# A change to a kernel

A Trainium2 kernel in Tile for eight cores. Each change is traced through the code before it is run; then its result is given, and at the end why.

## The inputs

From the reference program:

~~~python
kernel_name = 'mk_seq_preln_d1_jaxref_r4_d149d0'
~~~

The reference program's inputs, by name, type and shape, before any split over the cores:

~~~text
L0_attn_x: bfloat16 [4, 2048, 256]
L0_attn_in_proj_w: bfloat16 [4, 1024, 256]
L0_attn_conv_w: bfloat16 [4, 512, 4]
L0_attn_conv_b: bfloat16 [4, 512]
L0_attn_x_proj_w: bfloat16 [4, 48, 512]
L0_attn_dt_proj_w: bfloat16 [4, 512, 16]
L0_attn_dt_proj_b: bfloat16 [4, 512]
L0_attn_A_log: bfloat16 [4, 512, 16]
L0_attn_D_skip: bfloat16 [4, 512]
L0_attn_out_proj_w: bfloat16 [4, 256, 512]
L0_attn_ln_w: bfloat16 [4, 256]
L0_attn_ln_b: bfloat16 [4, 256]
L0_ffn_w_gate: bfloat16 [704, 256]
L0_ffn_w_up: bfloat16 [704, 256]
L0_ffn_w_down: bfloat16 [256, 704]
~~~

## The kernel

This version passes the check below. Parts that the changes do not touch are left out, as marked.

~~~python
import numpy as np
import concourse.bass as bass
import concourse.tile as tile
from concourse import mybir
from concourse.libnrt import PhysicalAddress, get_dma_mask_from_physical
F = mybir.dt.float32
BF = mybir.dt.bfloat16
I32 = mybir.dt.int32
AF = mybir.ActivationFunctionType
OP = mybir.AluOpType
AX = mybir.AxisListType
P, T, NL, NC, NS = 128, 512, 4, 4, 16
EPS = 1e-5
PRE = "L0_attn_"
def input_shard_spec():
    return {
        "L0_attn_x": (("core_a", "core_b"), None, None),
        "L0_attn_conv_w": (None, "hbm", None),
        "L0_attn_conv_b": (None, "hbm"),
        "L0_attn_x_proj_w": (None, None, "hbm"),
        "L0_attn_dt_proj_w": (None, "hbm", None),
        "L0_attn_dt_proj_b": (None, "hbm"),
# ... lines 23 to 28 left out
class K:
    def __init__(self, tc, ins, out):
        self.tc, self.nc, self.ins, self.out = tc, tc.nc, ins, out
        self.now = self.pet = self.poolt = 0.0
        self.g = -NU
    def a(self, n):
        return self.ins[PRE + n]
    def pe_use(self, us, ready=0.0):
        self.pet = max(self.pet, self.now, ready) + us
        return self.pet + 0.3
    def room(self, lim=1.2):
        yield
        while self.pet > self.now + lim:
            yield
    def until(self, t):
        yield
        while self.now < t:
            yield
def pair_send(k, dst, src, sem):
    n = 16
    for arm in k.tc.SwitchCoreId([mybir.EngineType.Pool], n=128):
        me = arm.pa.phys
        pd = me ^ 1
        pa = PhysicalAddress.from_phys(pd)
        mask = get_dma_mask_from_physical(me, pd)
        assert bin(mask).count("1") == n
        k.cc.remote_dma(dst, src(arm.logical % 2) if callable(src) else src, remote_sem=sem, pid=pa.pnc, routing_id=pa.rid, dma_engine_mask=mask)
    return n
def rstd_small(k, mv, nt, res, sm):
    nc = k.nc
    v = sm.tile([P, nt], F, name="ln_v")
    nc.vector.tensor_scalar(v[:], mv[:, :, 1], EPS, None, OP.add)
    w = sm.tile([P, nt], F, name="ln_w_")
    nc.vector.tensor_scalar(w[:], mv[:, :, 1], -0.5, -0.5 * EPS, OP.mult, OP.add)
    yield
    hi = sm.tile([P, nt], I32, name="ln_i")
    nc.vector.tensor_scalar(hi[:], v[:].bitcast(I32), 1, None, OP.logical_shift_right)
    yield
    r = sm.tile([P, nt], F, name="ln_r")
    nc.vector.tensor_scalar(r[:].bitcast(I32), hi[:], -1.0, float(0x5F3759DF), OP.mult, OP.add)
    k.now += 0.35
    for _ in range(3):
        yield
        q = sm.tile([P, nt], F, name="ln_q")
# ... lines 73 to 76 left out
        r2 = sm.tile([P, nt], F, name="ln_r")
# ... lines 78 to 80 left out
    nm = sm.tile([P, nt], F, name="ln_nm")
    nc.vector.scalar_tensor_tensor(nm[:], mv[:, :, 0], -1.0, r[:], OP.mult, OP.mult)
    res += [r, nm]
def ln_tokens(k, srcs, dsts, sm=None, split=False):
    nc, sm = k.nc, sm or k.sm
    nt = len(srcs)
    mv = sm.tile([P, nt, 2], F, name="ln_mv")
    st = sm.tile([P, nt, 6], F, name="ln_st")
# ... lines 89 to 99 left out
    yield from k.until(t)
    for j, (x, d) in enumerate(zip(srcs, dsts)):
        if split and j % 2:
            nc.vector.tensor_scalar(d, x, r[:, j : j + 1], nm[:, j : j + 1], OP.mult, OP.add)
        else:
            nc.scalar.activation(d, x, AF.Identity, bias=nm[:, j : j + 1], scale=r[:, j : j + 1])
    yield from k.until(t + 0.4 * nt + 0.3)
MAGIC = 1.5 * 2**22
def pause(n):
    for _ in range(n):
        yield
def quant(k, x, out, nb, B, np_=P):
    nc = k.nc
    V = nc.vector
    W = B.W
    n = nb * 16
    us = lambda f: setattr(k, "now", k.now + f * n / 960.0 + 0.1)
    b3 = lambda ap: ap.rearrange("p (b e) -> p b e", e=16)
    am = B.sm.tile([P, 44], F, name="q_am")[:np_, :nb]
    V.tensor_reduce(am, b3(x), AX.X, OP.max, apply_absolute_value=True)
    us(1)
    yield
    sc = B.sm.tile([P, 44], F, name="q_sc")[:np_, :nb]
    V.tensor_scalar(sc, am, (1.0 + 4e-7) / 6.0, 1e-12, OP.mult, OP.max)
    yield
    iv = B.sm.tile([P, 44], F, name="q_iv")[:np_, :nb]
    V.reciprocal(iv, sc)
    yield
    us(0.4)
    yield
    t, m = (z[:np_, :n] for z in B.tmp())
    W.tensor_tensor(b3(t), b3(x), iv.unsqueeze(2).to_broadcast([np_, nb, 16]), OP.mult)
    us(1)
    yield
    V.tensor_scalar(m.bitcast(I32), t.bitcast(I32), 0x7F800000, None, OP.bitwise_and)
    yield
    V.tensor_scalar(m, m, 1.0, MAGIC, OP.max, OP.mult)
    us(1)
    yield
    V.tensor_tensor(t, t, m, OP.add)
    us(1)
    yield
    V.tensor_tensor(t, t, m, OP.subtract)
    us(1)
    yield
    if len(out.shape) == 3:
        j = out.shape[1]
        sj = sc.rearrange("p (j b) -> p j b", j=j).unsqueeze(3).to_broadcast([np_, j, nb // j, 16])
        W.tensor_tensor(
            out.rearrange("p j (b e) -> p j b e", e=16), t.rearrange("p (j b e) -> p j b e", j=j, e=16), sj, OP.mult
        )
    else:
        W.tensor_tensor(b3(out), b3(t), sc.unsqueeze(2).to_broadcast([np_, nb, 16]), OP.mult)
    us(1)
    yield
def load_small(k):
    nc = k.nc
    casts = []
    def ld(name, shape, src, eng, swap=False):
        t = k.cp.tile(shape, BF, name=name + "_b")
        if swap:
            eng.dma_start(out=t[:, :, 0], in_=src[:, :, 0])
            eng.dma_start(out=t[0:64, :, 1], in_=src[64:128, :, 1])
            eng.dma_start(out=t[64:128, :, 1], in_=src[0:64, :, 1])
        else:
            eng.dma_start(out=t[:], in_=src)
        f = k.cp.tile(shape, F, name=name)
        casts.append(lambda: nc.gpsimd.tensor_copy(f[:], t[:]))
        return f
    with nc.allow_non_contiguous_dma(reason="small parameter loads"):
        k.convw = ld("convw", [P, NL, 2, 4], k.a("conv_w").rearrange("l (b p) k -> p l b k", p=P), nc.scalar)
        k.cbr = k.cp.tile([P, 256], BF, name="cbr")
        for lo, hi, so in ((0, 128, 0), (128, 192, 192), (192, 256, 128)):
            nc.scalar.dma_start(out=k.cbr[0:97:32, lo:hi], in_=k.a("conv_b")[:, so : so + hi - lo])
        k.ones = k.cp.tile([P, T], BF, name="ones")
        nc.vector.memset(k.ones[:], 1.0)
        k.dtb = ld("dtb", [P, NL, 2], k.a("dt_proj_b").rearrange("l (b p) -> p l b", p=P), nc.gpsimd, True)
        k.alog = ld("alog", [P, NL, 2, NS], k.a("A_log").rearrange("l (b p) n -> p l b n", p=P), nc.scalar, True)
        k.dsk = ld("dsk", [P, NL, 2], k.a("D_skip").rearrange("l (b p) -> p l b", p=P), nc.gpsimd, True)
        k.lnw = ld("lnw", [P, NL, 2], k.a("ln_w").rearrange("l (b p) -> p l b", p=P), nc.gpsimd)
        k.lnb = ld("lnb", [P, NL, 2], k.a("ln_b").rearrange("l (b p) -> p l b", p=P), nc.gpsimd)
        for n in ("lnw", "lnb"):
            t = k.cp.tile([P, 256], BF, name=n + "3")
            nc.gpsimd.dma_start(out=t[:], in_=k.a(n[:2] + "_" + n[2:])[NL - 1, :].unsqueeze(0).to_broadcast([P, 256]))
            setattr(k, n + "3", t)
    return casts
def make_A(k):
    nc = k.nc
    V = nc.vector
    n = NL * 2 * NS
    fl = lambda t: t[:].rearrange("p l b n -> p (l b n)")
    v = fl(k.alog)
    LOG2E = 1.4426950408889634
    L_HI = 0.693145751953125
    L_LO = 1.42860682030941723212e-6
    M0 = 1.5 * 2**23
    kf2 = k.fs.tile([P, 704], F, name="q_t")
# ... lines 197 to 200 left out
    r2 = k.fs.tile([P, 704], F, name="q_m")
# ... lines 202 to 214 left out
    k.A = k.cp.tile([P, NL, 2, NS], F, name="A_neg")
    V.tensor_tensor(fl(k.A), p, ki.bitcast(F), OP.mult)
def weight_loads(k, l):
    nc = k.nc
    st = k.wst
    inw, ow = k.a("in_proj_w"), k.a("out_proj_w")
    half = k.half
    wi_n = k.lp.tile([P, 4, 256], BF, name="wi_n")
    for g in range(2):
        nc.sync.dma_start(
            out=wi_n[:, 2 * g : 2 * g + 2, :],
            in_=inw[l, bass.ds(half * 256 + g * 512, 256), :].rearrange("(b p) m -> p b m", p=P),
        )
    wo_n = k.lp.tile([P, 2, 512], BF, name="wo_n")
    nc.sync.dma_start(out=wo_n[:, :, 0:256], in_=ow[l, :, bass.ds(half * 256, 256)].rearrange("(b p) i -> p b i", p=P))
    nc.sync.dma_start(out=wo_n[:, :, 256:512], in_=ow[l, :, bass.ds(256 - half * 256, 256)].rearrange("(b p) i -> p b i", p=P))
    xp_n = st.tile([48, 256], BF, name="xp_n")
    for lo, hi, so in ((0, 128, 0), (128, 192, 192), (192, 256, 128)):
        nc.sync.dma_start(out=xp_n[:, lo:hi], in_=k.a("x_proj_w")[l][:, so : so + hi - lo])
    dw_n = st.tile([P, 2, 16], BF, name="dw_n")
    dws = k.a("dt_proj_w")[l].rearrange("(b p) r -> p b r", p=P)
    nc.sync.dma_start(out=dw_n[:, 0], in_=dws[:, 0])
    nc.sync.dma_start(out=dw_n[0:64, 1], in_=dws[64:128, 1])
    nc.sync.dma_start(out=dw_n[64:128, 1], in_=dws[0:64, 1])
    k.stage[l] = (wi_n, wo_n, xp_n, dw_n)
def layer_weights(k, l):
    nc = k.nc
    w = k.W[l] = {}
    wp = k.wp
    wi_n, wo_n, xp_n, dw_n = k.stage.pop(l)
    w["wi"] = wp.tile([P, 2, 512], F, name="wi", bufs=1)
    for m in range(2):
        ps = k.pm.tile([P, 512], BF, name="mm")
        for b in range(4):
            nc.tensor.transpose(ps[:, b * P : (b + 1) * P], wi_n[:, b, m * P : (m + 1) * P], k.idb[:])
        yield
        nc.scalar.copy(w["wi"][:, m, :], ps[:])
    w["xp"] = wp.tile([P, 2, 48], F, name="xp", bufs=1)
    ps = k.pm.tile([P, 512], BF, name="mm")
# ... lines 254 to 259 left out
    for lo, hi, f in ((0, 16, 0.5), (16, 32, 0.25), (32, 48, 0.5)):
        nc.scalar.mul(w["xp"][:, :, lo:hi], pv[:, :, lo:hi], f)
    w["dw"] = wp.tile([16, 256], F, name="dw", bufs=1)
    nc.scalar.copy(w["dw"][:], ps[:16, 128:384])
    yield
    w["cw"] = wp.tile([P, 2, 4, P], F, name="cw", bufs=1)
    for b in range(2):
        for j in range(4):
            cw = w["cw"][:, b, j, :]
            if l == 0:
                nc.vector.tensor_scalar(cw, k.idf[:], k.convw[:, l, b, j : j + 1], None, OP.mult)
            else:
                nc.scalar.activation(cw, k.idf[:], AF.Copy, scale=k.convw[:, l, b, j : j + 1])
                if j % 2:
                    yield
    w["D"] = wp.tile([P, 2, P], F, name="dD")
# ... lines 276 to 279 left out
def out_weights(k, l):
    nc = k.nc
    w = k.W[l]
    wo_n = w["wo_n"]
    w["wo"] = k.wp.tile([P, 4, 256], F, name="wo", bufs=1)
    for g in range(2):
        ps = k.pm.tile([P, 512], BF, name="mm")
        for kk in range(2):
            kb = 2 * g + kk
            for ob in range(2):
                nc.tensor.transpose(
                    ps[:, kk * 256 + ob * P : kk * 256 + ob * P + P], wo_n[:, ob, kb * P : (kb + 1) * P], k.idb[:]
                )
        yield from k.until(k.pe_use(0.4))
        nc.scalar.mul(w["wo"][:, 2 * g : 2 * g + 2, :].rearrange("p a b -> p (a b)"), ps[:], 0.5)
    yield
def stage_ln0(k, c):
    nc = k.nc
    xb = k.lp.tile([P, 4, 256], BF, name="xbot")
    nc.sync.dma_start(out=xb[:], in_=k.a("x")[0, c * T : (c + 1) * T, :].rearrange("(j p) m -> p j m", p=P))
    if c:
        yield from k.until(k.now + 3.0)
    xh = k.hp.tile([P, 4, 256], F, name="xhat")
    yield from ln_tokens(k, [xb[:, j, :] for j in range(4)], [xh[:, j, :] for j in range(4)], split=c == 0)
    xT = k.xp.tile([P, 2, T], F, name="xT")
    k.xT[0, c] = xT
    for m in range(2):
        ps = k.pm.tile([P, T], F, name="mm")
        for j in range(4):
            nc.tensor.transpose(ps[:, j * P : (j + 1) * P], xh[:, j, m * P : (m + 1) * P], k.idf[:])
        yield from k.until(k.pe_use(0.6))
        if c == 0 and m == 0:
            nc.vector.tensor_copy(xT[:, m, :], ps[:])
        else:
            nc.scalar.copy(xT[:, m, :], ps[:])
    yield
def halves(ap):
    return ap.rearrange("p (h t) -> p h t", h=2)
def stage_A(k, l, c):
    nc = k.nc
    w, xT = k.W[l], k.xT[l, c]
    xs = k.xs
    if c == 0:
        nc.gpsimd.memset(xs[:, :, 0:3], 0.0)
    else:
        nc.gpsimd.tensor_copy(xs[:, :, 0:3], xs[:, :, T : T + 3])
    zs = k.ap.tile([P, 2, 2, 256], F, name="zs", bufs=3)
    xc = k.ap.tile([P, 2, T], F, name="xc")
    def proj(b):
        ps = k.pm.tile([P, T], F, name="mm")
        for m in range(2):
            nc.tensor.matmul(ps[:], w["wi"][:, m, b * P : (b + 1) * P], xT[:, m, :], start=m == 0, stop=m == 1)
        return ps
    def conv(out):
        ps = [k.pm.tile([P, T], F, name="mm") for _ in range(2)]
        for b in range(2):
            lr = slice(32 * l, 32 * l + 1)
            nc.tensor.matmul(
                ps[b][:], k.cbr[lr, b * P : (b + 1) * P], k.ones[lr, :], start=True, stop=False, tile_position=(32 * l, 0)
            )
        for j in range(4):
            if j:
                yield from k.room(1.0)
            k.pe_use(1.15)
            for b in range(2):
                for r in (0, 64):
                    cc = r if b == 0 else 64 - r
                    nc.tensor.matmul(
                        ps[b][cc : cc + 64],
                        w["cw"][r : r + 64, b, j, r : r + 64],
                        xs[r : r + 64, b, j : j + T],
                        start=False,
                        stop=j == 3,
                        tile_position=(r, cc),
                    )
        out += ps
    def tanh(dst, ps):
        nc.scalar.activation(dst, halves(ps[:]), AF.Tanh, scale=0.5)
    def gate(dst, ps):
        nc.vector.scalar_tensor_tensor(dst, dst, 1.0, halves(ps[:]), OP.add, OP.mult)
    def gate2(dst, ps):
        gate(dst, ps)
        k.now += 0.6
    p0 = proj(0)
    t0 = k.pe_use(2.1)
    yield from k.room()
    p1 = proj(1)
    t1 = k.pe_use(2.1)
    yield from k.until(t0)
    nc.scalar.copy(xs[:, 0, 3 : T + 3], p0[:])
    yield from k.until(t1)
    nc.scalar.copy(xs[:, 1, 3 : T + 3], p1[:])
    def z_first():
        yield from k.room()
        p2 = proj(2)
        t2 = k.pe_use(2.1)
        yield from k.until(t2)
        tanh(zs[:, :, 0, :], p2)
        yield from k.until(t2 + 1.0)
        gate2(zs[:, :, 0, :], p2)
    def z_second():
        yield from k.room()
        p3 = proj(3)
        t3 = k.pe_use(2.1)
        yield from k.until(t3)
        tanh(zs[:, :, 1, :], p3)
        yield from k.until(t3 + 0.9)
        gate2(zs[:, :, 1, :], p3)
    i = l * NC + c
    if i:
        yield from z_first()
    cv = []
    yield from conv(cv)
    p0, p1 = cv
    tc_ = k.pet + 0.3
    yield from k.until(tc_)
    tanh(halves(xc[:, 0, :]), p0)
    tanh(halves(xc[:, 1, :]), p1)
    t0 = k.now + 0.9
    yield from k.until(t0)
    gate2(halves(xc[:, 0, :]), p0)
    yield from k.until(t0 + 0.6)
    gate2(halves(xc[:, 1, :]), p1)
    yield from k.room()
    ps = k.pm.tile([P, T], F, name="mm")
    for b in range(2):
        nc.tensor.matmul(ps[:48], w["xp"][:, b, :], xc[:, b, :], start=b == 0, stop=b == 1)
    tx = k.pe_use(2.1)
    if i:
        yield from z_second()
    yield from k.until(tx)
    dp = k.ap.tile([48, T], F, name="dblp", bufs=1)
    nc.scalar.copy(dp[:], ps[:48])
    yield from k.until(max(k.now, tx) + 0.9)
    n = pair_send(k, k.dbl_r[i][:, :], dp[:], k.sems[2 * i])
    k.cc.wait_inc(k.sems[2 * i], n, acquire=[k.dbl_r[i][:, :]])
    k.act[i] = dict(zs=zs, xc=xc, dp=dp)
    if i == 0:
        k.z_late = (z_first, z_second)
def stage_B(k, l, c):
    nc = k.nc
    i = l * NC + c
    w, s = k.W[l], k.act[i]
    dr = k.ap.tile([P, T], F, name="dblr", bufs=1)[:48]
    nc.sync.dma_start(out=dr, in_=k.dbl_r[i][:, :])
    yield from k.until(k.now + 6.0)
    db = s["dp"]
    nc.vector.tensor_tensor(db[:], dr, db[:], OP.add)
    k.now += 0.6
    yield
    nc.sync.dma_start(out=k.bc_d[i][:, :], in_=db[16:48, :])
    de = k.ap.tile([P, 2, T], F, name="delta")
    du = k.ap.tile([P, 2, T], F, name="du")
    pss = []
    t = []
    for b in range(2):
        ps = k.pm.tile([P, T], F, name="mm")
        nc.tensor.matmul(ps[:], w["dw"][:, b * P : (b + 1) * P], db[:16, :], start=True, stop=True)
        t.append(k.pe_use(1.1))
        pss.append(ps)
    for b in range(2):
        yield from k.until(t[b])
        nc.scalar.activation(de[:, b, :], pss[b][:], AF.Softplus, bias=k.dtb[:, l, b : b + 1])
    s["bc"] = {}
    yield from k.until(k.now + 2.5)
    nc.vector.tensor_tensor(du[:], de[:], s["xc"][:], OP.mult)
    k.now += 1.1
    s.update(de=de, du=du)
    while i and k.g < (i - 1) * NU + 11:
        yield
    yield from k.room()
    ps = k.pm.tile([P, T], F, name="mm")
    for j in range(4):
        nc.tensor.transpose(ps[:, j * 48 : (j + 1) * 48], db[:, j * P : (j + 1) * P], k.idf[:48, :48])
    yield from k.until(k.pe_use(0.4))
    bT = s["bT"] = k.ap.tile([P, 4, 16], F, name="bT", bufs=1)
    nc.scalar.copy(bT[:], ps[:, :192].rearrange("p (j n) -> p j n", n=48)[:, :, 16:32])
    duT = s["duT"] = k.ap.tile([P, 4, 256], F, name="duT", bufs=1)
    for g in range(2):
        yield from k.room()
        ps = k.pm.tile([P, T], F, name="mm")
        for j in range(2):
            for b in range(2):
                tt = slice((2 * g + j) * P, (2 * g + j + 1) * P)
                nc.tensor.transpose(ps[:, j * 256 + b * P : j * 256 + b * P + P], du[:, b, tt], k.idf[:])
        yield from k.until(k.pe_use(0.5))
        nc.scalar.copy(duT[:, 2 * g : 2 * g + 2, :].rearrange("p j m -> p (j m)"), ps[:])
    yield
def bc_load(k, i, q):
    nc = k.nc
    if q >= 8:
        i, q = i + 1, q - 8
    if i >= NL * NC:
        return
    Bt = None
    Ct = k.bp.tile([P, 2, T], F, name="Ct")
    if q not in pe_pairs(i):
        Bt = k.bp.tile([P, 2, T], F, name="Bt", bufs=2)
        nc.sync.dma_start(out=Bt[:], in_=k.bc_d[i][2 * q : 2 * q + 2, :].unsqueeze(0).to_broadcast([P, 2, T]))
    nc.sync.dma_start(out=Ct[:], in_=k.bc_d[i][16 + 2 * q : 18 + 2 * q, :].unsqueeze(0).to_broadcast([P, 2, T]))
    k.act[i]["bc"][q] = (Bt, Ct)
NU = 16
POOL_B0 = (1, 3, 5, 9, 11, 14)
POOL_B = (1, 4, 8, 11, 14)
def pe_pairs(i):
    return (1, 3, 6) if i else (3, 6)
class Scan:
    def __init__(self, k):
        self.k = k
        self.dA, self.dB, self.hc, self.y, self.done, self.bd = {}, {}, {}, {}, {}, {}
        self.want, self.sub = 2 * pe_pairs(0)[0], 0
        self.first = 1
        self.N = NL * NC * NU
    def loc(self, g):
        i, u = divmod(g, NU)
        return i, u, u // 2, u % 2
    def exps(self, g):
        if g >= self.N:
            return
        k, nc = self.k, self.k.nc
        i, u, q, b = self.loc(g)
        s, l = k.act[i], i // NC
        dA = k.sp.tile([P, 2, T], F, name="dA", bufs=9)
        for e in range(2):
            n = 2 * q + e
            nc.scalar.activation(dA[:, e, :], s["de"][:, b, :], AF.Exp, scale=k.A[:, l, b, n : n + 1])
        self.dA[g] = dA
    def scaled(self, g, ops=8):
        k, nc = self.k, self.k.nc
        for _ in range(ops):
            t = self.want
            if t >= self.N or g < self.first:
                return
            i, u, q, b = self.loc(t)
            s = k.act[i]
            e, j = divmod(self.sub, 4)
            if j == 0:
                self.bd[t, e] = k.bp.tile([P, 4, 256], F, name="bd", bufs=2)
            n = 2 * q + e
            nc.scalar.activation(
                self.bd[t, e][:, j, :], s["duT"][:, j, :], AF.Copy, scale=s["bT"][:, j, n : n + 1]
            )
            self.sub += 1
            if self.sub == 8:
                self.sub = 0
                at = [2 * q for q in pe_pairs(i)]
                n = at.index(u) + 1
                self.want = i * NU + (at[n] if n < len(at) else NU + 2 * pe_pairs(i + 1)[0])
                self.first = max(t, self.want - 5)
    def turned(self, g):
# ... lines 530 to 532 left out
        i, u, q, b = self.loc(g)
        if q not in pe_pairs(i):
            return
        self.dB[g] = []
        for e in range(2):
            bd = self.bd[g - b, e]
            ps = k.pm.tile([P, T], F, name="mm")
            for j in range(4):
                nc.tensor.transpose(ps[:, j * P : (j + 1) * P], bd[:, j, b * P : (b + 1) * P], k.idf[:])
            self.dB[g].append(ps[:])
        k.pe_use(1.0)
    def bmul(self, g, pool):
        if g >= self.N:
            return
        k, nc = self.k, self.k.nc
        i, u, q, b = self.loc(g)
        if g in self.dB or q in pe_pairs(i):
            return
        if pool and (u not in (POOL_B if i else POOL_B0) if i <= NL * NC - NC else k.poolt > k.now + 5.0):
            return
        s = k.act[i]
        Bt = s["bc"][q][0]
        dB = k.sp.tile([P, 2, T], F, name="dB")
        eng = nc.gpsimd if pool else nc.vector
        if pool:
            k.poolt = max(k.poolt, k.now) + 2.3
        else:
            k.now += 1.14
        eng.tensor_tensor(dB[:], Bt[:], s["du"][:, b, :].unsqueeze(1).to_broadcast([P, 2, T]), OP.mult)
        self.dB[g] = [dB[:, e, :] for e in range(2)]
    def scan(self, g, slot):
        k, nc = self.k, self.k.nc
        i, u, q, b = self.loc(g)
        c = i % NC
        h, dB = self.dA.pop(g), self.dB.pop(g)
        for e in range(2):
            n = 2 * q + e
            init = 0.0 if c == 0 else k.st[:, b, n : n + 1]
            nc.vector.tensor_tensor_scan(h[:, e, :], h[:, e, :], dB[e], init, OP.mult, OP.add)
            k.now += 1.18
            slot()
            if e == 0:
                self.turned(g + 2)
        if c < NC - 1:
            nc.gpsimd.tensor_copy(k.st[:, b, 2 * q : 2 * q + 2], h[:, :, T - 1])
        eng = nc.vector if g == self.N - 1 else nc.gpsimd
        eng.tensor_tensor(h[:], h[:], k.act[i]["bc"][q][1][:], OP.mult)
        k.poolt = max(k.poolt, k.now) + (2.5 if c < NC - 1 else 2.3)
        self.hc[g] = h
        self.done[g] = k.poolt
    def ysum(self, g):
        if g < 0:
            return
        k, nc = self.k, self.k.nc
        i, u, q, b = self.loc(g)
        if b == 0:
            return
        s, w = k.act[i], k.W[i // NC]
        if q == 0:
            self.y[i] = [k.py.tile([P, T], F, name=f"y{z}") for z in range(2)]
        Y = self.y[i]
        hc = [self.hc.pop(g - 1), self.hc.pop(g)]
        def quads(lhs, rhs, start, stop):
            for b in range(2):
                for r in (0, 64):
                    cc = r if b == 0 else 64 - r
                    nc.tensor.matmul(
                        Y[b][cc : cc + 64],
                        lhs(b)[r : r + 64, r : r + 64],
                        rhs(b)[r : r + 64],
                        start=start,
                        stop=stop,
                        tile_position=(r, cc),
                    )
        if q == 0:
            quads(lambda b: w["D"][:, b, :], lambda b: s["xc"][:, b, :], True, False)
        k.pe_use(3.2 if q == 0 else 2.1, self.done.pop(g))
        for e in range(2):
            quads(lambda b: k.idf, lambda b: hc[b][:, e, :], False, q == 7 and e == 1)
    def gate(self, i):
        if i < 0:
            return
        zs = self.k.act[i]["zs"]
        for b in range(2):
            self.k.nc.vector.tensor_tensor(zs[:, :, b, :], halves(self.y[i][b][:]), zs[:, :, b, :], OP.mult)
            self.k.now += 0.6
def half_x(k, l, c):
    hx = k.hp.tile([P, 4, 256], F, name="xhat")
    k.nc.sync.dma_start(out=hx[:, 0:2, :], in_=k.xT[l, c][:, :, bass.ds(k.half * 256, 256)])
    return hx
def half_y(k, l, c):
    nc = k.nc
    i = l * NC + c
    ysel = k.ap.tile([P, 4, 256], F, name="yo", bufs=1)
    nc.sync.dma_start(
        out=ysel[:, 0:2, :], in_=k.act[i]["zs"][:, bass.ds(k.half, 1)].rearrange("p h b t -> p (h b) t")
    )
    nc.sync.dma_start(out=ysel[:, 2:4, :], in_=k.y_r[i][:, :].rearrange("p (b t) -> p b t", b=2))
    return ysel
def stage_E(k, l, c):
    nc = k.nc
    i = l * NC + c
    w, s, xT = k.W[l], k.act[i], k.xT[l, c]
    y = s["zs"]
    yield from k.until(k.now + 1.0)
    n = pair_send(
        k,
        k.y_r[i][:, :],
        lambda h: y[:, 1 - h].rearrange("p b t -> p (b t)"),
        k.sems[2 * i + 1],
    )
    k.cc.wait_inc(k.sems[2 * i + 1], n, acquire=[k.y_r[i][:, :]])
    if l == NL - 1:
        k.last_queue.append(c)
        return
    hx = half_x(k, l, c)
    yield from k.until(k.now + 3.0)
    ysel = half_y(k, l, c)
    xsel, xh = hx[:, 0:2, :], hx[:, 2:4, :]
    yield from k.until(k.now + 4.0)
    ps = k.pe.tile([P, 2, 256], F, name="mm")
    yield from out_proj(k, w, ps, ysel, xsel)
    yield from ln_tokens(k, [ps[:, j, :] for j in range(2)], [xh[:, j, :] for j in range(2)])
    yield from k.room()
    ps = k.pe.tile([P, 2, 256], F, name="mm")
    for m in range(2):
        for j in range(2):
            nc.tensor.transpose(ps[:, m, j * P : (j + 1) * P], xh[:, j, m * P : (m + 1) * P], k.idf[:])
    yield from k.until(k.pe_use(1.1))
    nh = xsel
    for m in range(2):
        nc.scalar.activation(nh[:, m, :], ps[:, m, :], AF.Identity, bias=k.lnb[:, l, m : m + 1], scale=k.lnw[:, l, m : m + 1])
    yield from k.until(k.now + 2.0)
    hs = bass.ds(k.half * 256, 256)
    ho = bass.ds(256 - k.half * 256, 256)
    nx = k.xp.tile([P, 2, T], F, name="xT")
    k.xT[l + 1, c] = nx
    sem = k.sems[2 * NL * NC + NC + 1 + i]
    n = pair_send(k, k.x_r[i][:, :], nh.rearrange("p b t -> p (b t)"), sem)
    k.cc.wait_inc(sem, n, acquire=[k.x_r[i][:, :]])
    nc.sync.dma_start(out=nx[:, :, hs], in_=nh)
    nc.sync.dma_start(out=nx[:, :, ho], in_=k.x_r[i][:, :].rearrange("p (b t) -> p b t", b=2))
    yield
    if c == NC - 1:
        yield from out_weights(k, l + 1)
def out_proj(k, w, ps, ysel, xsel):
    nc = k.nc
    for j in range(2):
        yield from k.room()
        tk = slice(j * P, (j + 1) * P)
        for kb in range(4):
            if kb == 2:
                k.pe_use(1.05)
                yield from k.room(1.0)
            nc.tensor.matmul(ps[:, j, :], ysel[:, kb, tk], w["wo"][:, kb, :], start=kb == 0, stop=False)
        for m in range(2):
            nc.tensor.matmul(ps[:, j, m * P : (m + 1) * P], xsel[:, m, tk], k.idf[:], start=False, stop=m == 1)
        t = k.pe_use(1.6)
    yield from k.until(t)
def ffn_weights(k):
    nc = k.nc
    mine = k.lp.tile([P, 2, 704], BF, name="hb")[:].rearrange("p a b -> p (a b)").bitcast(F)[:, :480]
    nc.gpsimd.memset(mine, 0.0)
    md = mine[:, 352:480].bitcast(BF)
    gs = k.lp.tile([P, 704], F, name="g_s")
    gb = gs[:, 256:512].bitcast(BF).rearrange("p (a b) -> p a b", a=2)
    db = gs[:, 512:600].bitcast(BF)
    wf = gs[:, 0:256]
    nc.sync.dma_start(out=gb[:88, 0, :], in_=k.ins["L0_ffn_w_gate"][:, :])
    nc.sync.dma_start(out=gb[:88, 1, :], in_=k.ins["L0_ffn_w_up"][:, :])
    for c in range(4):
        nc.sync.dma_start(out=db[32 * c : 32 * c + 32, :], in_=k.ins["L0_ffn_w_down"][:, 176 * c : 176 * c + 176])
    yield
    for g in range(2):
        nc.scalar.copy(wf[:88], gb[:88, g, :])
        yield
        yield from quant(k, wf[:88], wf[:88], 16, Temps(k), 88)
        ps = k.pe.tile([P, T], F, name="mm")
        for m in range(2):
            nc.tensor.transpose(ps[:, m * 88 : (m + 1) * 88], wf[:88, m * P : (m + 1) * P], k.idf[:88, :88])
        yield
        nc.scalar.copy(mine[:, g * 176 : (g + 1) * 176], ps[:, :176])
    nc.scalar.copy(wf[:, :176], db)
    yield
    yield from quant(k, wf[:, :176], db, 11, Temps(k), P)
    ps = k.pe.tile([P, T], BF, name="mm")
    for h in range(2):
        nc.tensor.transpose(ps[:88, h * P : (h + 1) * P], db[:, h * 88 : (h + 1) * 88], k.idb[:])
    yield
    nc.scalar.copy(md[:88, :], ps[:88, :256])
    yield
    yield
    yield
    k.mine = mine
def ffn_gather(k):
    inc = k.cc.remote_dma_broadcast_einops(k.fw[:], k.mine, remote_sem=k.sems[2 * NL * NC + NC], repeat="R p f -> S p R f")
    k.cc.wait_inc(k.sems[2 * NL * NC + NC], inc, acquire=[k.fw[:]])
    yield
def last_x(k, c):
    nc = k.nc
    hx = half_x(k, NL - 1, c)
    xb = k.lp.tile([P, 4, 256], BF, name="xbot")[:, 0:2, :]
    nc.sync.dma_start(
        out=xb,
        in_=k.a("x")[0, bass.ds(k.half * 256 + c * T, 256), :].rearrange("(j p) m -> p j m", p=P),
    )
    return hx, xb
class Temps:
    def __init__(self, k):
        self.k, self.sm, self.W = k, k.sm, k.nc.vector
    def tmp(self):
        return [self.k.fs.tile([P, 704], F, name=n)[:] for n in ("q_t", "q_m")]
class Steady(Temps):
    def __init__(self, k, ysel):
        super().__init__(k)
        self.pre, self.post = k.pm, k.pe
        self.ys = ysel[:].rearrange("p a b -> p (a b)")
        self.t = k.xp.tile([P, 2, T], F, name="xT")[:].rearrange("p a b -> p (a b)")
        self.sm = self
        self.ffn = False
    def tile(self, shape, dtype, name):
        pool = self.k.sm2 if name.startswith("q_") and not self.ffn else self.k.sm
        return pool.tile(shape, dtype, name=name)
    def x4(self):
        return self.t[:, 0:512]
    def h0(self):
        t = self.k.lp.tile([P, 4, 256], BF, name="wi_n")
        return t[:].rearrange("p a b -> p (a b)").bitcast(F)
    def hqT(self):
        return self.t[:, 512:1024]
    def ot(self):
        return self.t[:, 512:768].bitcast(BF).rearrange("p (j m) -> p j m", m=256)
    def gs(self, z):
        if z:
            return self.k.xp.tile([P, 2, T], F, name="xT")[:].rearrange("p a b -> p (a b)")[:, 0:704]
        return self.k.lp.tile([P, 704], F, name="g_s")[:]
    def hb(self):
        return self.k.lp.tile([P, 2, 704], BF, name="hb")[:]
    def hbT(self):
        return self.k.lp.tile([P, 2, 512], BF, name="wo_n")[:].rearrange("p a (r m) -> p (a r) m", m=P)
    def tmp(self):
        if self.ffn:
            return super().tmp()
        return self.ys[:, 0:512], self.ys[:, 512:1024]
class Tail:
    def __init__(self, k, j):
        self.k, self.sm, self.at = k, self, 704
        self.W = k.nc.gpsimd if j else k.nc.vector
        self.pre = self.post = k.pm
        names = ("dA", "dB", "dA", "dA", "dA" if j else "dB")
        bufs = {"dA": 9}
        self.t = [
            k.sp.tile([P, 2, T], F, name=n, bufs=bufs.get(n, 3))[:].rearrange("p a b -> p (a b)") for n in names
        ]
    def tile(self, shape, dtype, name):
        n = int(np.prod(shape[1:]))
        ap = self.t[3][:, self.at : self.at + n].bitcast(dtype)
        self.at += n
        assert self.at <= 1024
        return ap.rearrange("p (a b) -> p a b", a=shape[1]) if len(shape) == 3 else ap
    def x4(self):
        return self.t[0][:, 0:256]
    def h0(self):
        return self.t[0][:, 256:512]
    def hqT(self):
        return self.t[0][:, 512:768]
    def ot(self):
        return self.t[0][:, 768:896].bitcast(BF).rearrange("p (j m) -> p j m", m=256)
    def gs(self, z):
        return self.t[1][:, 0:704]
    def hb(self):
        return self.t[2][:, 0:352].bitcast(BF).rearrange("p (j m) -> p j m", j=1)
    def hbT(self):
        return self.t[2][:, 512:1024].bitcast(BF).rearrange("p (r m) -> p r m", r=8)
    def tmp(self):
        return [self.t[3][:, :704], self.t[4][:, :704]]
def both(*gens):
    gens = list(gens)
    while gens:
        for g in list(gens):
            if next(g, StopIteration) is StopIteration:
                gens.remove(g)
        if gens:
            yield
def bank(k, pool):
    return pool.tile([P, T], F, name="mm")
def tok(t):
    return t.rearrange("p (j m) -> p j m", m=256)
def last_pre(k, js, ysel, hx, xb, B):
    nc = k.nc
    w = k.W[NL - 1]
    nj, j0 = len(js), js[0]
    js_ = range(nj)
    yield from k.room()
    ps = bank(k, B.pre)
    pv = tok(ps[:])
    for jj, j in enumerate(js):
        tk = slice(j * P, (j + 1) * P)
        for kb in range(4):
            nc.tensor.matmul(pv[:, jj, :], ysel[:, kb, tk], w["wo"][:, kb, :], start=kb == 0, stop=kb == 3)
            if kb == 1:
                for m in range(2):
                    nc.tensor.matmul(pv[:, jj, m * P : (m + 1) * P], hx[:, m, tk], k.idf[:], start=False, stop=False)
        td = k.pe_use(2.7)
        yield from k.room()
    yield from k.until(td)
    x4 = B.x4t = tok(B.x4())
# ... lines 840 to 853 left out
    hqT = B.hqTt = B.hqT().rearrange("p (m t) -> p m t", m=2)
    yield from k.room()
    ps = bank(k, B.pre)
    for m in range(2):
        for j in js_:
            lo = m * nj * P + j * P
            nc.tensor.transpose(ps[:, lo : lo + P], hv[:, j, m * P : (m + 1) * P], k.idf[:])
    yield from k.until(k.pe_use(0.53 * nj))
    nc.scalar.copy(hqT, ps[:, : 2 * nj * P].rearrange("p (m t) -> p m t", m=2))
    yield from k.until(k.now + 0.3)
def last_post(k, nj, B):
# ... lines 865 to 868 left out
    def up(lo, off, j):
        pg = bank(k, B.post)
        for m in range(2):
            nc.tensor.matmul(
                pg[:, :352].rearrange("p (r c) -> p r c", r=4),
                hqT[:, m, j * P : (j + 1) * P],
                k.fw[:, lo // 88 : lo // 88 + 4, off + m * 88 : off + m * 88 + 88],
                start=m == 0,
                stop=m == 1,
            )
        return pg
    def glu(z, part):
# ... lines 881 to 883 left out
        for lo, j in part:
            yield from k.room()
            pg.append(up(lo, 0, j))
            td = k.pe_use(1.5)
        yield from k.until(td)
        for z in range(2):
            nc.scalar.activation(gj[z], pg[z][:, :352], AF.Silu)
        pg = []
        for lo, j in part:
            yield from k.room()
            pg.append(up(lo, 176, j))
            td = k.pe_use(1.5)
        yield from k.until(td + 0.3)
        for z in range(2):
# ... lines 898 to 901 left out
    if nj == 2:
        yield from glu(0, [(0, j) for j in js_])
        yield from both(quant(k, B.g[0], hb[:, :, 0:352], 44, B), glu(1, [(352, j) for j in js_]))
        yield from quant(k, B.g[1], hb[:, :, 352:704], 44, B)
    else:
        yield from glu(0, [(0, 0), (352, 0)])
        yield from quant(k, B.g[0], hb[:, 0, :], 44, B)
    def down(j):
        hbT = B.hbT()
        ps = bank(k, B.post)[:].bitcast(BF).rearrange("p (r m) -> p r m", r=8)
        for r in range(8):
            nc.tensor.transpose(ps[:88, r, :], hb[:, j, r * 88 : r * 88 + 88], k.idb[:])
        yield from k.until(k.pe_use(0.5))
        nc.scalar.copy(hbT[:88], ps[:88])
        yield from k.until(k.now + 0.7)
        yield from k.room()
        po = bank(k, B.post)
        fd = k.fw[:, :, 352:480].bitcast(BF)
        for r in range(8):
# ... lines 921 to 927 left out
            )
        yield from k.until(k.pe_use(1.2))
        nc.vector.tensor_tensor(ot[:, j, :], po[:, :256], x4[:, j, :], OP.add)
        k.now += 0.3
# ... lines 932 to 934 left out
def put_out(k, c, j0, ot, ev, sem, wait=False):
# ... lines 936 to 941 left out
    for j in range(nj):
        for hf in range(2):
            t0 = c * T + hf * 256 + (j0 + j) * P
            nc.sync.dma_start(
                out=k.out[:, t0 : t0 + P, :],
                in_=ev[:, :, j * 256 : (j + 1) * 256].rearrange("(b hf) p m -> hf b p m", hf=2)[hf],
            )
def kernel(tc, ins, outs):
# ... lines 950 to 952 left out
    with ExitStack() as es:
        pool = lambda n, b, **kw: es.enter_context(tc.tile_pool(name=n, bufs=b, **kw))
# ... lines 955 to 960 left out
        k.hp = pool("xhat", 1)
        k.ap = pool("acts", 2)
        k.bp = pool("bc", 3)
        k.sp = pool("scan", 3)
# ... lines 965 to 967 left out
        k.py = pool("py", 1, space=bass.MemoryType.PSUM)
        k.pe = k.pm
        k.act, k.xT, k.W, k.stage = {}, {}, {}, {}
        nst = NL * NC
        k.dbl_r = [nc.dram_tensor(f"dblr{i}", [48, T], F) for i in range(nst)]
        k.y_r = [nc.dram_tensor(f"yr{i}", [P, T], F) for i in range(nst)]
        k.bc_d = [nc.dram_tensor(f"bcd{i}", [32, T], F) for i in range(nst)]
        k.x_r = [nc.dram_tensor(f"xr{i}", [P, 512], F) for i in range(nst - NC)]
        k.ev = [nc.dram_tensor(f"ev{c}", [8, P, 512], BF) for c in range(NC - 1)]
        k.ev_t = [nc.dram_tensor(f"evt{j}", [8, P, 256], BF) for j in range(2)]
        k.fw = k.cp.tile([P, 8, 480], F, name="fw")
        k.st = k.cp.tile([P, 2, NS], F, name="state")
        k.xs = k.cp.tile([P, 2, T + 3], F, name="xs")
        k.idf = k.cp.tile([P, P], F, name="idf")
        k.idb = k.cp.tile([P, P], BF, name="idb")
# ... lines 983 to 990 left out
        with tc.collective(replica_groups=[list(range(8))], shared_outs=shared, sems=3 * nst + 2) as cc:
            k.cc, k.sems = cc, cc.sems
            with tc.manual_schedule():
                def run(gen):
                    for _ in gen:
                        k.now += 0.5
# ... lines 997 to 1002 left out
                w0 = layer_weights(k, 0)
                for n, _ in enumerate(ln0):
                    k.now += 0.5
                    if n < 3:
# ... lines 1007 to 1010 left out
                next(fw)
                def rest():
                    yield from fw
                    yield from k.until(k.now + 2.0)
                    yield from ffn_gather(k)
                def front(i):
                    l, c = divmod(i, NC)
                    if i == 1:
                        yield from stage_ln0(k, 1)
                        ln0_ready.append(1)
                    elif i >= NC and c == 0:
                        yield from layer_weights(k, l)
                    yield from stage_A(k, l, c)
                    yield
                    yield from stage_B(k, l, c)
                ln0_ready = []
                fr = [front(1), 4]
                for stage in (stage_A, stage_B):
                    for _ in stage(k, 0, 0):
                        k.now += 0.5
                        next(fw if stage is stage_A else fr[0], None)
                sc = Scan(k)
                bc_load(k, 0, 0)
                bc_load(k, 0, 1)
                def ln0s():
                    while not ln0_ready:
                        yield
                    for c in (2, 3):
                        yield from stage_ln0(k, c)
                def late():
                    for z in k.z_late:
                        yield from z()
                    yield from out_weights(k, 0)
                active = []
                k.last_queue = []
                post_queue = []
                def pres():
                    for c in range(NC):
                        hx, xb = last_x(k, c)
                        while not k.last_queue:
                            yield
                        k.last_queue.pop(0)
                        if c < NC - 1:
                            yield from k.until(k.now + 3.0)
                        ysel = half_y(k, NL - 1, c)
                        yield from k.until(k.now + 4.0)
                        if c < NC - 1:
                            B = Steady(k, ysel)
                            yield from last_pre(k, (0, 1), ysel, hx, xb, B)
                            post_queue.append((c, B))
                            continue
                        def chain(j):
                            B = Tail(k, j)
                            if j:
                                yield from k.until(k.now + 6.0)
                            yield from last_pre(k, (j,), ysel, hx, xb, B)
                            yield from last_post(k, 1, B)
                            yield from put_out(k, c, j, B.ot(), k.ev_t[j][:, :, :], k.sems[2 * nst + c if j else -1])
                        yield from both(chain(0), chain(1))
                def posts():
                    for c in range(NC - 1):
                        while not post_queue:
                            yield
                        c, B = post_queue.pop(0)
                        B.ffn = True
                        yield from last_post(k, 2, B)
                        yield from put_out(k, c, 0, B.ot(), k.ev[c][:, :, :], k.sems[2 * nst + c], c < NC - 2)
                posting = []
                def slot(bump=0.0, only=None):
                    k.now += bump + (0.1 if posting else 0.0)
                    for r in range(max([gen[1] for gen in active], default=0)):
                        for gen in [only] if only else list(active):
                            if gen[1] > r and gen in active and next(gen[0], StopIteration) is StopIteration:
                                active.remove(gen)
                for g in (0, 1):
                    sc.exps(g)
                    sc.bmul(g, True)
                sc.bmul(0, False)
                for g in range(sc.N):
                    i, u = divmod(g, NU)
                    if u == 0:
                        if i == 0:
                            active += [fr, [late(), 1], [rest(), 1], [ln0s(), 1]]
                        if i % NC == 2 and i + 2 < nst:
                            weight_loads(k, i // NC + 1)
                    if u == 12 and i + 1 < nst:
                        k.g = g
                        while fr in active:
                            slot(0.3, fr if 1 < i < NL * NC - 4 else None)
                        if i + 2 < nst:
                            fr = [front(i + 2), 4 if i < 2 else 3]
                            active.append(fr)
                    if u % 2 == 0:
                        bc_load(k, i, u // 2 + 2)
                    sc.exps(g + 2)
                    k.g = g
                    w = sc.want - g
                    sc.scaled(g, 8 if w <= 2 else 3 if sc.want - sc.first < 5 else 2)
                    sc.bmul(g + 2, True)
                    sc.bmul(g + 1, False)
                    slot()
                    sc.scan(g, slot)
                    if u == 2:
                        sc.gate(i - 1)
                    sc.ysum(g - 1)
                    if u == 2 and i > 0:
                        active.append([stage_E(k, *divmod(i - 1, NC)), 1])
                        if i == nst - NC + 1:
                            active += [[pres(), 3], [posts(), 3]]
                            posting.append(1)
                sc.ysum(sc.N - 1)
                sc.gate(nst - 1)
                active.append([stage_E(k, NL - 1, NC - 1), 1])
                while active:
                    slot(0.3)
~~~

## The check

Each version is built for the chip and then run in the instruction-level simulator with its race detector on. The run must end, and the outputs must be finite and agree with the reference within bounds. A version can fail by a data race, a semaphore race, a deadlock, NaN or inf, wrong values, a read of memory that it has not written, or a refusal by the build. The simulator fills memory that was never written with NaN and refuses most reads of bytes that still belong to an earlier tile. Tile gives a tile its slot at its first write; tiles of one tag take their slots in the order in which the code first writes them, while other ready work may be reordered; a deadlock over slots is found when the kernel is built.

## Change 1, to the kernel above

~~~diff
--- before.py
+++ after.py
@@ -291,7 +291,7 @@
                     ps[:, kk * 256 + ob * P : kk * 256 + ob * P + P], wo_n[:, ob, kb * P : (kb + 1) * P], k.idb[:]
                 )
         yield from k.until(k.pe_use(0.4))
-        nc.scalar.mul(w["wo"][:, 2 * g : 2 * g + 2, :].rearrange("p a b -> p (a b)"), ps[:], 0.5)
+        nc.scalar.copy(w["wo"][:, 2 * g : 2 * g + 2, :].rearrange("p a b -> p (a b)"), ps[:])
     yield
 def stage_ln0(k, c):
     nc = k.nc
@@ -369,33 +369,25 @@
     nc.scalar.copy(xs[:, 0, 3 : T + 3], p0[:])
     yield from k.until(t1)
     nc.scalar.copy(xs[:, 1, 3 : T + 3], p1[:])
-    def z_first():
-        yield from k.room()
-        p2 = proj(2)
-        t2 = k.pe_use(2.1)
-        yield from k.until(t2)
-        tanh(zs[:, :, 0, :], p2)
-        yield from k.until(t2 + 1.0)
-        gate2(zs[:, :, 0, :], p2)
-    def z_second():
-        yield from k.room()
-        p3 = proj(3)
-        t3 = k.pe_use(2.1)
-        yield from k.until(t3)
-        tanh(zs[:, :, 1, :], p3)
-        yield from k.until(t3 + 0.9)
-        gate2(zs[:, :, 1, :], p3)
+    def z_all():
+        ps = []
+        for b in range(2):
+            yield from k.room()
+            ps.append(proj(2 + b))
+            t = k.pe_use(2.1)
+        yield from k.until(t)
+        for b in range(2):
+            nc.scalar.activation(zs[:, :, b, :], halves(ps[b][:]), AF.Silu)
+        yield
     i = l * NC + c
-    if i:
-        yield from z_first()
     cv = []
     yield from conv(cv)
     p0, p1 = cv
-    tc_ = k.pet + 0.3
+    tc_ = k.pet + (1.6 if i else 0.3)
     yield from k.until(tc_)
     tanh(halves(xc[:, 0, :]), p0)
     tanh(halves(xc[:, 1, :]), p1)
-    t0 = k.now + 0.9
+    t0 = k.now + (1.6 if i else 0.9)
     yield from k.until(t0)
     gate2(halves(xc[:, 0, :]), p0)
     yield from k.until(t0 + 0.6)
@@ -405,8 +397,6 @@
     for b in range(2):
         nc.tensor.matmul(ps[:48], w["xp"][:, b, :], xc[:, b, :], start=b == 0, stop=b == 1)
     tx = k.pe_use(2.1)
-    if i:
-        yield from z_second()
     yield from k.until(tx)
     dp = k.ap.tile([48, T], F, name="dblp", bufs=1)
     nc.scalar.copy(dp[:], ps[:48])
@@ -415,14 +405,26 @@
     k.cc.wait_inc(k.sems[2 * i], n, acquire=[k.dbl_r[i][:, :]])
     k.act[i] = dict(zs=zs, xc=xc, dp=dp)
     if i == 0:
-        k.z_late = (z_first, z_second)
+        k.z_late = (z_all,)
+    else:
+        k.act[i]["proj"] = proj
 def stage_B(k, l, c):
     nc = k.nc
     i = l * NC + c
     w, s = k.W[l], k.act[i]
     dr = k.ap.tile([P, T], F, name="dblr", bufs=1)[:48]
     nc.sync.dma_start(out=dr, in_=k.dbl_r[i][:, :])
-    yield from k.until(k.now + 6.0)
+    t = k.now + 6.0
+    z = []
+    if i:
+        for b in range(2):
+            yield from k.room()
+            z.append(s["proj"](2 + b))
+            tz = k.pe_use(2.1)
+            if i > NL * NC - NC:
+                yield from k.until(tz)
+                nc.scalar.activation(s["zs"][:, :, b, :], halves(z.pop()[:]), AF.Silu)
+    yield from k.until(t)
     db = s["dp"]
     nc.vector.tensor_tensor(db[:], dr, db[:], OP.add)
     k.now += 0.6
@@ -440,11 +442,19 @@
     for b in range(2):
         yield from k.until(t[b])
         nc.scalar.activation(de[:, b, :], pss[b][:], AF.Softplus, bias=k.dtb[:, l, b : b + 1])
+    for b, ps in enumerate(z):
+        nc.scalar.activation(s["zs"][:, :, b, :], halves(ps[:]), AF.Silu)
     s["bc"] = {}
     yield from k.until(k.now + 2.5)
     nc.vector.tensor_tensor(du[:], de[:], s["xc"][:], OP.mult)
     k.now += 1.1
     s.update(de=de, du=du)
+    if i:
+        yield from turn_du(k, i)
+def turn_du(k, i):
+    nc = k.nc
+    s = k.act[i]
+    db, du = s["dp"], s["du"]
     while i and k.g < (i - 1) * NU + 11:
         yield
     yield from k.room()
@@ -454,7 +464,7 @@
     yield from k.until(k.pe_use(0.4))
     bT = s["bT"] = k.ap.tile([P, 4, 16], F, name="bT", bufs=1)
     nc.scalar.copy(bT[:], ps[:, :192].rearrange("p (j n) -> p j n", n=48)[:, :, 16:32])
-    duT = s["duT"] = k.ap.tile([P, 4, 256], F, name="duT", bufs=1)
+    duT = k.ap.tile([P, 4, 256], F, name="duT", bufs=1)
     for g in range(2):
         yield from k.room()
         ps = k.pm.tile([P, T], F, name="mm")
@@ -464,6 +474,7 @@
                 nc.tensor.transpose(ps[:, j * 256 + b * P : j * 256 + b * P + P], du[:, b, tt], k.idf[:])
         yield from k.until(k.pe_use(0.5))
         nc.scalar.copy(duT[:, 2 * g : 2 * g + 2, :].rearrange("p j m -> p (j m)"), ps[:])
+    s["duT"] = duT
     yield
 def bc_load(k, i, q):
     nc = k.nc
@@ -512,6 +523,8 @@
                 return
             i, u, q, b = self.loc(t)
             s = k.act[i]
+            if "duT" not in s:
+                return
             e, j = divmod(self.sub, 4)
             if j == 0:
                 self.bd[t, e] = k.bp.tile([P, 4, 256], F, name="bd", bufs=2)
@@ -658,7 +671,7 @@
     for m in range(2):
         for j in range(2):
             nc.tensor.transpose(ps[:, m, j * P : (j + 1) * P], xh[:, j, m * P : (m + 1) * P], k.idf[:])
-    yield from k.until(k.pe_use(1.1))
+    yield from k.until(k.pe_use(1.1) + 2.0)
     nh = xsel
     for m in range(2):
         nc.scalar.activation(nh[:, m, :], ps[:, m, :], AF.Identity, bias=k.lnb[:, l, m : m + 1], scale=k.lnw[:, l, m : m + 1])
@@ -705,7 +718,7 @@
     yield
     for g in range(2):
         nc.scalar.copy(wf[:88], gb[:88, g, :])
-        yield
+        yield from k.until(k.now + 2.5 * g)
         yield from quant(k, wf[:88], wf[:88], 16, Temps(k), 88)
         ps = k.pe.tile([P, T], F, name="mm")
         for m in range(2):
@@ -1024,7 +1037,7 @@
                     yield
                     yield from stage_B(k, l, c)
                 ln0_ready = []
-                fr = [front(1), 4]
+                fr = [front(1), 6]
                 for stage in (stage_A, stage_B):
                     for _ in stage(k, 0, 0):
                         k.now += 0.5
@@ -1090,7 +1103,8 @@
                     i, u = divmod(g, NU)
                     if u == 0:
                         if i == 0:
-                            active += [fr, [late(), 1], [rest(), 1], [ln0s(), 1]]
+                            du0 = [turn_du(k, 0), 2]
+                            active += [du0, fr]
                         if i % NC == 2 and i + 2 < nst:
                             weight_loads(k, i // NC + 1)
                     if u == 12 and i + 1 < nst:
@@ -1102,6 +1116,10 @@
                             active.append(fr)
                     if u % 2 == 0:
                         bc_load(k, i, u // 2 + 2)
+                    if g == 3:
+                        while du0 in active:
+                            slot(0.3, du0)
+                        active += [[late(), 1], [rest(), 1], [ln0s(), 1]]
                     sc.exps(g + 2)
                     k.g = g
                     w = sc.want - g
@@ -1114,7 +1132,7 @@
                         sc.gate(i - 1)
                     sc.ysum(g - 1)
                     if u == 2 and i > 0:
-                        active.append([stage_E(k, *divmod(i - 1, NC)), 1])
+                        active.append([stage_E(k, *divmod(i - 1, NC)), 2])
                         if i == nst - NC + 1:
                             active += [[pres(), 3], [posts(), 3]]
                             posting.append(1)
~~~

### Trace

1. Hunks in order.
 - `out_weights`: `wo` copied, no longer scaled by 0.5.
 - `stage_A`: `z_first`/`z_second` removed. `z_all` takes two `mm` banks and writes `zs` with Silu. The delays change, and `proj` is stored in `k.act[i]`.
 - `stage_B`: for i > 0 it calls `proj(2)` and `proj(3)` and reads both banks with Silu.
 - `turn_du` is split out. `duT` is published only after its copies, and `scaled` returns while it is missing.
 - Delays change in `stage_E` and `ffn_weights`. Rates: `fr` 4 to 6, `stage_E` 1 to 2.
 - `du0` joins `active` at g = 0. `late`, `rest` and `ln0s` join at g = 3.

2. Scale. The old gate was `(tanh(z/2)+1)*z`, which is 2·silu(z), undone by the 0.5 in `wo`. Silu gives silu(z), and `wo` is now unscaled. Is every reader of `wo` covered? `out_proj` and `last_pre` read `w["wo"]`, and all of it comes from `out_weights`. Is every writer of `zs` changed? Both the i = 0 path (`z_all`) and the i > 0 path use Silu. `xc` keeps tanh and `gate2`, and its factor stays with the `xp` scales. The values agree.

3. Legality. `activation(zs[:, :, b, :], halves(ps[b][:]), AF.Silu)` reads an fp32 PSUM bank and writes SBUF as [128, 2, 256], the same views the tanh used. Silu is already used in `glu`. The Trainium skill (ScalarE: Activation LUTs) says a function missing from the active set gives garbage, but that the back end puts a load before each activation needing one. Only time is lost.

4. `z` in `stage_B`. For i = 1..12 the list holds two banks until `for b, ps in enumerate(z)`. For i = 13, 14, 15 each Silu follows its `proj` and `z.pop()` empties the list, so the later loop runs zero times. Every half of `zs` is written once. For i = 0 `z` stays empty and `z_all` writes. `sc.gate(i - 1)` runs at u = 2 of the next block, after front(i-1) was drained at u = 12 two blocks' halves earlier, so writes come first in code. For i = 0 the gate is at g = 18; `late` starts at g = 3 with at least 48 slots and needs only a few steps for `z_all`.

5. Operands of the late `proj`. It closes over `w["wi"]` (bufs=1) and `xT`. Could `layer_weights(l+1)` overwrite `wi` first? front(4) is created only after `while fr in active` has drained front(3), which holds stage_B(3). `xT[l, c]` is read later still by `half_x`, so its lifetime is not lengthened.

6. `mm` banks. `z` holds two banks while `pss` takes two, `turned` up to four (u = 2 and 3), and stage_E one. Could PE wait for a slot that never frees? Scans read `turned` banks and need only earlier PE writes. Softplus for `pss[0]` needs only its own matmul, and the Silus stand right behind the Softplus pair without a yield between. Every reader of `z` depends on earlier PE work. A cycle needs an ACT instruction between them that awaits later PE work. Interleaved copies of other generators could be such instructions, but each that reads a bank is emitted after its own PE work. The pool size is in left-out lines, so this stays an unproven possibility.

7. `duT` and `bd`. At i = 0 `want` = 6, `first` = 1. At g = 1 and 2 `scaled` may return early because of `"duT" not in s`. At g = 3 `while du0 in active` finishes `turn_du`. Then g = 3 issues 2 ops (3 to `want`; `want - first` is 5), and g = 4 allows 8, which completes the eight pieces before `turned(6)` inside `scan(4)`. For i = 1: `want` = 18, `first` = 13, and front(1), including `turn_du`, is drained at g = 12. The last block works likewise: front(15) is drained at g = 236. No missing `bd` key.

8. `duT`, `bT` and `dblp` have bufs=1. `turn_du(1)` waits for `k.g` ≥ 11, after the u = 12 pair was finished by g = 10, so old readers precede. `dblp`: `turn_du(0)` transposes `db` while front(1) runs at rate 6 and later writes dp(1). front(1) must first pace through projections, four conv groups and xp over many microseconds. The reads come first.

9. `ln0s` starts at g = 3. Is `xT[0, 2]` there when front(2) begins at g = 12? Three slots per g give about 27 steps at rate 1, plus drain slots of front(1), which step all generators (`None` for i = 0). stage_ln0(2) needs `until(now + 3.0)`, about four steps at 1.2 us per slot, the statistics, and rstd with three iterations. Parts of `ln_tokens` and `rstd_small` are left out, so the count is about 20 to 27. It is tight, but not shown to miss.

10. `xhat` has bufs=1. `stage_E(0)` writes `hx` shortly after g = 18. If ln0 for c = 3 first writes `xh` later than that, its ACT writes would wait for `hx`, whose later ACT writes (`nh`) come behind them: a cycle. Available: g = 3 to 18 is 48 slots, plus one or two for `until(now + 1.0)` and the drain slots at g = 12. Needed: one full stage_ln0 (about 26 to 30) plus up to the second's writes (20 to 25), so about 46 to 55. The unseen yields decide it; this is the main risk.

11. The remaining places. The longer waits in `stage_E` and `ffn_weights` touch no data. Semaphores 2i, 2i+1 and the waits beside them are unchanged. `rest` later still gathers `fw` long before `last_post`. `late` ends with `out_weights(0)`, needed at about g = 20, and its step count is small.

12. Weighing. No certain fault was found. The riskiest new access is the shared `xhat` slot between the delayed `ln0s` and `stage_E(0)`, where a miss would be a slot deadlock at build. Its neighbour is the `xT[0, 2]` lookup. The new `zs` reads close on the drain `while fr in active`, and the `bd` reads on `while du0 in active`. The delays look matched to one another, so the forecast is a pass, with deadlock the first alternative.

Verdict before the run: it passes the check (chance of passing: 62 in 100).

### Result

The version deadlocked.

~~~text
concourse.bass_interp.DeadlockException: Deadlock detected!
Tile mm_1147 (needed by I-1148, InstMatmult from kernel.py::439) is waiting for a slot of tag 'mm' (without tag= or offset=, a tile's tag is its name) of pool 'pmm' (bufs=6); all of that tag's slots are held by mm_1078, mm_1093, mm_1102, mm_1107, mm_1127, mm_1132.
Tile Ct_1269 (needed by I-1270, InstDMACopy from kernel.py::490) is waiting for a slot of tag 'Ct' (without tag= or offset=, a tile's tag is its name) of pool 'bc' (bufs=3); all of that tag's slots are held by Ct_1083, Ct_1216, Ct_878.
If the tiles on a line above must be live at the same time, raise bufs= for their tag or give some of them another tag.
Core 0, ins I-1150, InstMatmult from kernel.py::439 deadlocked waiting for instruction I-1148, InstMatmult from kernel.py::439 to start in instruction I-1150
Core 0, ins I-1158, InstActivation from kernel.py::444 deadlocked waiting for instruction I-1148, InstMatmult from kernel.py::439 to complete in instruction I-1158
Core 0, ins I-1169, InstActivation from kernel.py::444 deadlocked waiting for instruction I-1150, InstMatmult from kernel.py::439 to complete in instruction I-1169
Core 0, ins I-1169, InstActivation from kernel.py::444 deadlocked waiting for instruction I-1158, InstActivation from kernel.py::444 to start in instruction I-1169
Core 0, ins I-1170, InstActivation from kernel.py::446 deadlocked waiting for instruction I-1169, InstActivation from kernel.py::444 to start in instruction I-1170
Core 0, ins I-1171, InstActivation from kernel.py::446 deadlocked waiting for instruction I-1170, InstActivation from kernel.py::446 to start in instruction I-1171
Core 0, ins I-1184, InstTensorTensor from kernel.py::449 deadlocked waiting for instruction I-1169, InstActivation from kernel.py::444 to complete in instruction I-1184
Core 0, ins I-1184, InstTensorTensor from kernel.py::449 deadlocked waiting for instruction I-1158, InstActivation from kernel.py::444 to complete in instruction I-1184
[cut]
~~~

## Trying a fix

All six `mm` slots are held when the first `w["dw"]` matmul, I-1148, needs mm_1147. By the spacing of the numbers, mm_1078 and mm_1093 are likely the two banks in `z`. The pairs 1102/1107 and 1127/1132, five apart, fit `turned(12)` and `turned(13)`. Their readers are `scan(12)` and `scan(13)`, emitted after the u = 12 drain and so behind the `du` multiply I-1184 on DVE. That multiply waits for Softplus I-1158 and I-1169, which wait for the matmuls. The Silus I-1170 and I-1171, which would free `z`, stand behind Softplus. The late `enumerate(z)` loop closes the cycle: 2 + 4 banks leave none for `pss`. The cut message adds Ct_1269, a consequence. Each `z` bank must be read before `pss` is written, for every i, as i > 12 already does.

~~~diff
--- before.py
+++ after.py
@@ -416,13 +416,10 @@
     nc.sync.dma_start(out=dr, in_=k.dbl_r[i][:, :])
     t = k.now + 6.0
-    z = []
     if i:
         for b in range(2):
             yield from k.room()
-            z.append(s["proj"](2 + b))
-            tz = k.pe_use(2.1)
-            if i > NL * NC - NC:
-                yield from k.until(tz)
-                nc.scalar.activation(s["zs"][:, :, b, :], halves(z.pop()[:]), AF.Silu)
+            pz = s["proj"](2 + b)
+            yield from k.until(k.pe_use(2.1))
+            nc.scalar.activation(s["zs"][:, :, b, :], halves(pz[:]), AF.Silu)
     yield from k.until(t)
     db = s["dp"]
@@ -443,6 +440,4 @@
         yield from k.until(t[b])
         nc.scalar.activation(de[:, b, :], pss[b][:], AF.Softplus, bias=k.dtb[:, l, b : b + 1])
-    for b, ps in enumerate(z):
-        nc.scalar.activation(s["zs"][:, :, b, :], halves(ps[:]), AF.Silu)
     s["bc"] = {}
     yield from k.until(k.now + 2.5)
~~~

Each projection's bank is now freed by a Silu that waits for its own matmuls and stands before Softplus. The four `turned` banks and the two of `pss` then make exactly six. The new risk is that `until` delays stage_B by some steps, so that a bank of `stage_E` or `ln0s` meets those six. The delayed `ln0s` and the single `xhat` slot may also hide a second deadlock. A pass is somewhat more likely than not. Chance of passing: 62 in 100.

The patched version passed the check.

The run confirms that reading each `z` bank before `pss` removes the deadlock; it does not prove which tile each number names, and the patched version was not run on a chip. The patch cures the fault. It gives up the Silus beside Softplus for i = 1 to 12. "for every i" is too strong: the message shows one block. `z_all` also holds two banks over a wait, and passed unchanged.

## Why change 1 failed

The rule comes from the code and the message: an `mm` slot returns only after its tile's last reader, and each engine starts its instructions in the written order. A reader that stands behind work needing a new tile cannot free a slot for that tile. Before change 1, each z bank of a block with i > 0 was read by its tanh and gate before that block's `stage_B` began.

On a chip. The build stops while the instructions are being ordered, so no program exists and nothing reaches a chip.

The trace in hindsight. Step 6 went wrong. It listed the holders, two for `z`, two for `pss`, "up to four" for `turned` and one for `stage_E`, but did not add them up. Without `stage_E`, which has not begun when front(1) is drained, they make eight. "Every reader of `z` depends on earlier PE work" holds in the written order but decides nothing: that work includes the `dw` matmuls, which themselves need new slots. For the same reason "A cycle needs an ACT instruction between them that awaits later PE work" is false: the Softplus before the Silus waits for a matmul written earlier, which has no slot. It also let the scans pass without looking at `du` ahead of them on VectorE.

The bank count was reachable although the pool line is left out. PSUM has 8 banks, `k.py` holds `y0` and `y1`, and `k.pe = k.pm`, so at most six remain.

The same step placed the four `turned` banks at "u = 2 and 3". That fits pair 1 of the later blocks. For block 0, `pe_pairs` gives (3, 6), so the tiles are for u = 6 and 7 and again for u = 12 and 13. The second group is live while front(1) is drained at u = 12.

Steps 9 and 10 feared a late `xT[0, 2]` and an `xhat` deadlock. The printed part of the message names neither, and the patched version, with those lines unchanged, met neither. Step 12 was therefore wrong to rank the `xhat` slot first and to leave the `mm` banks out.

To carry over. When a change holds tiles across a later allocation of the same tag, add up every tile of that tag live at that point against the tag's slots. Then check whether each holder's reader stands, on its in-order engine, behind an instruction that needs the new tile.
